# A change to a kernel

A Trainium2 kernel in raw Bass. Each change is traced through the code before it is run; then its result is given, and at the end why.

## The inputs

From the reference program:

~~~python
kernel_name = 'mk_decoder_postln_d1_seqx_r4_98a34b'
~~~

The reference program's inputs, by name, type and shape:

~~~text
x: float32 [4, 512, 256]
ctx_1024: float32 [4, 512, 256]
L0_attn_w_in: float32 [128, 256]
L0_attn_w_out: float32 [256, 128]
L0_attn_w_gate: float32 [256, 256]
L0_attn_b_gate: float32 [256]
L0_attn_log_decay: float32 [64]
L0_attn_frequency: float32 [64]
L0_attn_coupling: float32 [4, 16, 16]
L0_attn_w_mlp1: float32 [1024, 256]
L0_attn_b_mlp1: float32 [1024]
L0_attn_w_mlp2: float32 [256, 1024]
L0_attn_b_mlp2: float32 [256]
L0_attn_ln1_g: float32 [256]
L0_attn_ln1_b: float32 [256]
L0_attn_ln2_g: float32 [256]
L0_attn_ln2_b: float32 [256]
L0_xattn_wq_w: float32 [256, 256]
L0_xattn_wq_b: float32 [256]
L0_xattn_wk_w: float32 [256, 256]
L0_xattn_wk_b: float32 [256]
L0_xattn_wv_w: float32 [256, 256]
L0_xattn_wv_b: float32 [256]
L0_xattn_wo_w: float32 [256, 256]
L0_xattn_wo_b: float32 [256]
L0_ffn_Wr: float32 [48, 256]
L0_ffn_W1: float32 [48, 4, 256, 256]
L0_ffn_b1: float32 [48, 4, 256]
L0_ffn_W2: float32 [48, 4, 256, 64]
L0_ffn_b2: float32 [48, 4, 64]
~~~

## The kernel

This version passes the check below. Parts that the changes do not touch are left out, as marked.

~~~python
from contextlib import ExitStack
import numpy as np
import concourse.bass as bass
from concourse import mybir
F32 = mybir.dt.float32
BF16 = mybir.dt.bfloat16
U32 = mybir.dt.uint32
I32 = mybir.dt.int32
ALU = mybir.AluOpType
ACT = mybir.ActivationFunctionType
AX = mybir.AxisListType
P = 128
B, T, D = 4, 512, 256
TT = T // P
KT = D // P
# ... lines 16 to 19 left out
MLP = 1024
MT = MLP // P
NH, HD = 16, 16
GH = 4
NG = NH // GH
NPC = 3
NPR = 6
SK = NPR * HD
SX = SK + NPC
VW = 32
E, S = 48, 4
M2 = 256
KO = D // S
CAP = int(1.5 * B * T / E)
NP = E // 2
RING = 6
W1C = 2 * KT * S * M2
W2C = 2 * S * (M2 // P) * KO
EPS = 1e-5
NEG = -3.0e38
SHARED = [[(0,), (1,), (2,), (3,)], [(0,), (1,), (2,), (3,)], [(0, 1), (2, 3)], [(0, 1, 2, 3)]]
FIRST = [0, 4, 8, 10]
NSH = 11
SCORED = [[(i, h) for i in tiles for h in range(GH)] for tiles in ((0, 1), (2,), (3,), ())]
PREPARE = {
# ... lines 45 to 72 left out
V_G1, V_B1, V_G2, V_B2, V_BM, V_DEC, V_FRQ = 0, 2, 4, 6, 8, 16, 17
# ... lines 74 to 79 left out
    def now(self, b, k):
        return (b * self.per + (self.per + k)) * self.unit
    def before(self, b, k):
        return (b * self.per + k) * self.unit
def build(nc, x, ctx_in, w_in, w_gate, w_out, coupling, w_mlp1, w_mlp2, w_q, w_kv, w_o, w_r,
# ... lines 85 to 88 left out
    with stack:
        def sb(name, shape, dt=F32):
            return stack.enter_context(nc.sbuf_tensor(name, shape, dt))
        def sem(name):
            return stack.enter_context(nc.semaphore(name))
# ... lines 94 to 97 left out
        signals = []
        PS = stack.enter_context(nc.psum_tensor("PS", [P, 8 * 512], F32))
        def bank(n, k=1):
            return PS[:, n * 512:(n + k) * 512]
        X = sb("X", [P, B * TT, D])
        Y = sb("Y", [P, B * TT, D])
        A = sb("arena", [P, 20992])
        ring_a = sb("ring_a", [P, 3, W1C + W2C])
        ident = sb("ident", [P, P])
        identb = sb("identb", [P, P], BF16)
        cos_t = sb("cos_t", [P, C])
        sin_t = sb("sin_t", [P, C])
        vec = sb("vec", [P, VCOLS])
        row = sb("row", [P, RCOLS])
        wq_s = sb("wq_s", [P, KT, D])
        wkv_s = sb("wkv_s", [P, KT, 2 * D])
        wo_s = sb("wo_s", [P, KT, D])
        wr_s = sb("wr_s", [P, KT, 64])
        stats = sb("stats", [P, TT, 6])
# ... lines 117 to 120 left out
        causal = sb("causal", [P, T], BF16)
        junk = sb("junk", [P, 2, T], BF16)
        Mx = sb("Mx", [P, 2, TT, GH])
        Mr = sb("Mr", [P, TT, GH])
        nst = sb("nst", [P, 2, TT, GH, NPC], BF16)
        zrow = sb("zrow", [P, D])
        smz = sb("smz", [P, 1])
        rden = sb("rden", [P, TT, GH])
        used = [0]
        def carve(n):
            a = used[0]
# ... lines 132 to 141 stand in the diff
        decay = carve(T)
        rot = carve(T)
        rot2 = carve(T)
# ... lines 145 to 178 stand in the diff
        oT2 = yr[:, 2048:3072].rearrange("p (k n) -> p k n", k=KT)
        xs = yr[:, 3072:4096].rearrange("p (t n) -> p t n", t=TT)
        x2T = aT
        LGs = sb("LGs", [64, B, T])
        used[0] = 0
# ... lines 184 to 227 left out
        setup = sem("setup")
# ... lines 229 to 231 left out
        ln1 = signal("ln1", 2 * TT + TT)
        rs1 = signal("rs1", 2)
        xt1 = signal("xt1", 1)
        xe1 = signal("xe1", 2)
        beta = signal("beta", 2)
        rots = signal("rots", 5)
        gpre = signal("gpre", 1)
        gact = signal("gact", 1)
        yrot = signal("yrot", 2)
        hmm = signal("hmm", 1)
        hgs = signal("hgs", 1)
        res = signal("res", 3)
        ln2 = signal("ln2", 3 * TT)
        rs2 = signal("rs2", 2)
        xt2 = signal("xt2", 1)
        xe2 = signal("xe2", 2)
        m1 = signal("m1", MT)
        silu = signal("silu", MT)
        m2 = signal("m2", 1)
        ln3 = signal("ln3", 1 + 3 * TT)
        rs3 = signal("rs3", 2)
        c_in = signal("c_in", 1, 16)
        xs_in = signal("xs_in", 1, 16)
        xob = signal("xob", 1)
# ... lines 256 to 265 left out
        ksa = signal("ksa", 4)
        ksd = signal("ksd", 2)
        qsa = signal("qsa", 2)
        qsd = signal("qsd", 5)
        skt = signal("skt", 2 * NG)
        ske = signal("ske", 2 * NG)
        sqt = signal("sqt", 2 * NG)
        sqe = signal("sqe", 2 * NG)
# ... lines 274 to 324 left out
        vset = sem("vset")
# ... lines 326 to 330 left out
        CONSTS, SETUP, W_ONE = 12, 19, 16 * 13
        x_v = x.rearrange("b (t p) d -> b p t d", p=P)
        ctx_v = ctx_in.rearrange("b (t p) d -> b p t d", p=P)
        out_v = out.rearrange("b (t p) d -> p (b t) d", p=P)
        x2_v = x2_rows.rearrange("(b t p) d -> b p t d", p=P, b=B)
# ... lines 336 to 343 stand in the diff
                prev = None if first else (c, g - 1) if g > 0 else (b, NG - 1)
                then = None if last and g == NG - 1 else (c, g + 1) if g + 1 < NG else (c + 1, 0)
                for j in range(TT):
                    tables = []
                    if not first and not last:
                        tables.append((PREPARE, b + 1))
                        tables.append((FINISH, b))
                    if g == 0:
                        tables.append((ENTER, c))
                    steps = [], [], []
                    for table, batch in tables:
# ... lines 355 to 361 stand in the diff
        def _(sp):
            sp.sem_inc(x_in.s, 16)
            with sp.Fori(0, B) as b:
                sp.wait_ge(x_in.s, x_in.before(b, 1))
                sp.dma_start(X[:, bass.ts(b, TT), :], x_v[b]).then_inc(x_in.s, 16)
            for u in (1, 2):
                sp.dma_start(slot[u], experts[u]).then_inc(w_ring[u].s, 16)
            sp.wait_ge(consts, CONSTS)
            sp.dma_start(sums[B * T:, :].rearrange("(a p) d -> p a d", p=P), wide(zrow[:], B * TT))\
                .then_inc(zsum, 16)
            sp.sem_inc(c_in.s, 16)
            sp.sem_inc(xs_in.s, 16)
            sp.sem_inc(x2o.s, 32)
            def inputs(b):
                sp.wait_ge(ctp.s, ctp.before(b, KT))
                sp.dma_start(ctxb, ctx_v[b]).then_inc(c_in.s, 16)
                sp.wait_ge(ln3.s, ln3.now(b, 1 + 3 * TT))
                sp.wait_ge(xtp.s, xtp.before(b, KT))
                sp.dma_start(xs, X[:, bass.ts(b, TT), :]).then_inc(xs_in.s, 16)
            def outputs(b):
                sp.wait_ge(ln4.s, ln4.now(b, 2 + 3 * TT))
# ... lines 383 to 388 stand in the diff
                outputs(b)
            outputs(B - 1)
            for g in w_ring + b_ring:
                sp.sem_inc(g.s, 16)
            sp.wait_ge(lge.s, lge.now(B - 1, 1))
            sp.dma_start(b1_s, b1).then_inc(b1_in, 16)
            sp.wait_ge(x2o.s, x2o.now(B - 1, 2))
            sp.wait_ge(x2t.s, x2t.now(B - 1, KT))
            for u in range(RING):
                if u not in (1, 2):
                    sp.dma_start(slot[u], experts[u]).then_inc(w_ring[u].s, 16)
                sp.dma_start(b2_s[u], b2[u]).then_inc(b_ring[u].s, 16)
# ... lines 401 to 415 left out
        def _(pool):
# ... lines 417 to 442 left out
            def root(norm, rs, b, k):
                pool.wait_ge(norm.s, norm.now(b, k))
                pool.sem_inc(pool_held, 1)
                pool.tensor_scalar(ve[:], mv[:, :, 1], EPS, None, ALU.add).then_inc(rs.s, 1)
                pool.wait_ge(rs.s, rs.now(b, 1))
                pool.tensor_tensor(rstd[:], ve[:], mhalf[:], ALU.pow).then_inc(rs.s, 1)
            def rotated(b):
                pool.wait_ge(rots.s, rots.now(b, 5))
                pool.wait_ge(hmm.s, hmm.before(b, 1))
                y3 = ysc.rearrange("p (n c) -> p n c", c=C)
                pool.tensor_tensor(yc.rearrange("p (n c) -> p n c", c=C), y3,
                                   wide(cos_t[:], NCH), ALU.mult).then_inc(yrot.s, 1)
                pool.tensor_tensor(ys.rearrange("p (n c) -> p n c", c=C), y3,
                                   wide(sin_t[:], NCH), ALU.mult).then_inc(yrot.s, 1)
            def residual(b):
                pool.wait_ge(hgs.s, hgs.now(b, 1))
# ... lines 459 to 464 stand in the diff
                pool.wait_ge(res.s, res.now(b, 2))
# ... lines 466 to 484 stand in the diff
                xb = X[:, bass.ts(b, TT), :]
                pool.wait_ge(xs_in.s, xs_in.now(b, 1))
                pool.sem_inc(pool_held, 1)
                pool.tensor_tensor(xb, xb, wide(row[:, R_O:R_O + D], TT), ALU.add)\
# ... lines 489 to 554 left out
            for b in range(B):
                tiles = slice(b * TT, (b + 1) * TT)
# ... lines 557 to 569 left out
        def _(dve):
# ... lines 571 to 602 left out
                for t in range(TT):
                    dve.bn_aggr(mv[:, t, :], stats[:, t, :]).then_inc(sig.s, 1)
            def norm(sig, rs, src, dst, first, b, before=None):
# ... lines 606 to 612 stand in the diff
                                      ALU.subtract, ALU.mult).then_inc(sig.s, 1)
# ... lines 614 to 620 stand in the diff
                dve.wait_ge(beta.s, beta.now(b, 1))
                dve.tensor_tensor(rot.rearrange("p (n c) -> p n c", c=C), ps0,
                                  wide(cos_t[:], NCH), ALU.mult).then_inc(rots.s, 1)
                dve.tensor_tensor(rot2.rearrange("p (n c) -> p n c", c=C), ps1,
                                  wide(sin_t[:], NCH), ALU.mult).then_inc(rots.s, 1)
                dve.wait_ge(rots.s, rots.now(b, 2))
                dve.tensor_tensor(rot, rot, rot2, ALU.add).then_inc(rots.s, 1)
                dve.wait_ge(rots.s, rots.now(b, 3))
                dve.wait_ge(yrot.s, yrot.before(b, 2))
                dve.tensor_tensor_scan(ysc[:, ::-1], decay[:, ::-1], rot[:, ::-1], 0.0,
                                       ALU.mult, ALU.add).then_inc(rots.s, 1)
                dve.wait_ge(rots.s, rots.now(b, 4))
                first = ysc.rearrange("p (n c) -> p n c", c=C)[:, 1:, 0]
                dve.tensor_tensor(first, first, ps0[:, :NCH - 1, C - 1], ALU.add)\
                    .then_inc(rots.s, 1)
# ... lines 636 to 663 stand in the diff
                xb = X[:, bass.ts(b, TT), :]
                dve.tensor_tensor(xb, bank(6, 2).rearrange("p (t n) -> p t n", t=TT), xb,
                                  ALU.add).then_inc(ln3.s, 1)
# ... lines 667 to 684 stand in the diff
            def dve_key(b, m):
                dve.wait_ge(kpr.s, kpr.now(b, m + 1))
                dve.wait_ge(ksd.s, ksd.before(b, 2))
                dve.tensor_tensor(kq[:, 512 * m:512 * m + 512].rearrange("p (t n) -> p t n", t=2),
                                  spare(m).rearrange("p (t n) -> p t n", t=2),
                                  wide(row[:, R_K:R_K + D], 2), ALU.add).then_inc(kev.s, 1)
            def dve_split_k(b, k):
                if k == 1:
                    dve.wait_ge(ksa.s, ksa.now(b, 1))
                    dve.tensor_tensor(k_src, k_src, piece(st, 0), ALU.subtract).then_inc(ksd.s, 1)
                elif k == 3:
                    dve.wait_ge(ksa.s, ksa.now(b, 2))
                    dve.wait_ge(ksd.s, ksd.now(b, 1))
# ... lines 698 to 705 left out
            def dve_split_q(b, k):
                if k == 1:
                    dve.wait_ge(qsa.s, qsa.now(b, 1))
                    dve.tensor_tensor(q_src, q_src, piece(stq, 0), ALU.subtract)\
                        .then_inc(qsd.s, 1)
                    for n in (1, 2):
                        dve.tensor_copy(piece(stq, n), piece(stq, 0)).then_inc(qsd.s, 1)
                elif k == 3:
                    dve.wait_ge(qsa.s, qsa.now(b, 2))
                    dve.wait_ge(qsd.s, qsd.now(b, 1))
                    dve.tensor_tensor(piece(stq, 5), q_src, piece(stq, 3), ALU.subtract)\
                        .then_inc(qsd.s, 1)
# ... lines 718 to 723 stand in the diff
                    ins = dve.tensor_tensor(Vb[:, t, 8 * m:8 * m + 8, 0:HD],
                                            spare(m)[:, t * P:(t + 1) * P]
                                            .rearrange("p (h d) -> p h d", d=HD), bias, ALU.add)
                ins.then_inc(vev.s, 1)
            def dve_stack_q(b, n):
                dve.wait_ge(sqt.s, sqt.now(b, n + 1))
                q, m = n // 2, n % 2
                dve.tensor_copy(QTs[0:SK, GH * q:GH * q + GH, 2 * P * m:2 * P * (m + 1)],
                                spare(n).bitcast(BF16)[0:SK, :]
                                .rearrange("p (h n) -> p h n", h=GH)).then_inc(sqe.s, 1)
# ... lines 734 to 789 left out
            def dve_do(steps):
                for name, c, k in steps:
                    if name in dve_steps:
                        dve_steps[name](c, k)
            def dve_slot(b, g, j, prev, then, *steps):
# ... lines 795 to 798 left out
                dve_do(steps[0])
                if then is not None:
                    maxima(*then, SCORED[j][len(SCORED[j]) // 2:])
# ... lines 802 to 808 stand in the diff
            slots(0, dve_slot, first=True)
            with dve.Fori(0, B - 1) as b:
                slots(b, dve_slot)
            slots(B - 1, dve_slot, last=True)
            divide(B - 1, NG - 1)
            dve_do([(name, B - 1, k) for name, k in all_steps(FINISH)])
# ... lines 815 to 897 left out
            for b in range(B):
                xb = X[:, b * TT:(b + 1) * TT, :]
# ... lines 900 to 908 left out
        def _(act):
# ... lines 910 to 921 left out
            act.dma_start(wm2_s, w_mlp2.rearrange("(k p) n -> p k n", p=P)).then_inc(w_mlp, 16)
# ... lines 923 to 931 left out
            act.activation(mag, vec[:, V_DEC:V_DEC + 1], ACT.Sigmoid).then_inc(trig, 1)
            act.wait_ge(setup, 9)
# ... lines 934 to 965 stand in the diff
            def plain(written, read, dst):
                def step(b, k):
                    act.wait_ge(written.s, written.now(b, k + 1))
                    act.activation(dst[:, k, :], spare(k), ACT.Copy).then_inc(read.s, 1)
                return step
            def act_split_k(b, k):
                if k == 0:
                    act.wait_ge(kev.s, kev.now(b, 2))
                    act.wait_ge(skt.s, skt.before(b, 2 * NG))
                    act.activation(piece(st, 0), k_src, ACT.Copy).then_inc(ksa.s, 1)
                elif k == 2:
                    act.wait_ge(ksd.s, ksd.now(b, 1))
                    act.activation(piece(st, 1), k_src, ACT.Copy).then_inc(ksa.s, 1)
                elif k == 4:
                    act.wait_ge(ksa.s, ksa.now(b, 2))
                    act.activation(piece(st, 3, 2), piece(st, 0, 2), ACT.Copy).then_inc(ksa.s, 1)
                    act.activation(piece(st, 5), piece(st, 0), ACT.Copy).then_inc(ksa.s, 1)
            def act_split_q(b, k):
                if k == 0:
                    act.wait_ge(qev.s, qev.now(b, 2))
                    act.wait_ge(sqt.s, sqt.before(b, 2 * NG))
                    act.activation(piece(stq, 0), q_src, ACT.Copy).then_inc(qsa.s, 1)
                elif k == 2:
                    act.wait_ge(qsd.s, qsd.now(b, 1))
                    act.activation(piece(stq, 3), q_src, ACT.Copy).then_inc(qsa.s, 1)
            def act_stack_k(b, n):
                act.wait_ge(skt.s, skt.now(b, n + 1))
                q, m = n // 2, n % 2
                act.activation(KTs[0:SK, GH * q:GH * q + GH, 2 * P * m:2 * P * (m + 1)],
                               spare(n).bitcast(BF16)[0:SK, :]
                               .rearrange("p (h n) -> p h n", h=GH), ACT.Copy).then_inc(ske.s, 1)
            def act_logits(b, k):
                act.wait_ge(lgm.s, lgm.now(b, 1))
                act.activation(LGs[:, b, :], spare(0)[0:64, :], ACT.Copy).then_inc(lge.s, 1)
            def minus_max(b, g):
                for m in range(2):
                    act.wait_ge(ntp.s, ntp.now(b, 2 * g + m + 1))
                    act.activation(QTs[SK:SX, GH * g + 2 * m:GH * g + 2 * m + 2, :],
                                   spare(m).bitcast(BF16)[SK:SX, :]
# ... lines 1005 to 1027 left out
            def act_do(steps):
                for name, c, k in steps:
                    if name in act_steps:
                        act_steps[name](c, k)
            def act_slot(b, g, j, prev, then, *steps):
                if j == 0 and prev is not None:
                    group_out(*prev)
                exponentials(b, g, j)
                act_do(steps[0] + steps[1])
# ... lines 1037 to 1043 stand in the diff
                slots(b, act_slot)
            slots(B - 1, act_slot, last=True)
            group_out(B - 1, NG - 1)
            act_do([(name, B - 1, k) for name, k in all_steps(FINISH)])
# ... lines 1048 to 1090 left out
        def _(pe):
            for g in (xt1, beta, hmm, xt2, m1, m2):
                pe.sem_inc(g.s, g.per)
            pe.wait_ge(w_one, W_ONE)
            for v in range(2):
                mm = pe.matmul(PS[:, v * D:(v + 1) * D], cb_s, wout_s[:, v, :], start=True,
# ... lines 1097 to 1104 stand in the diff
                        mm = pe.transpose(bank(j)[:, t * P:(t + 1) * P],
                                          xn[:, t, j * P:(j + 1) * P], ident[:])
# ... lines 1107 to 1179 stand in the diff
                    pe.wait_ge(*read_by[k % 2])
                read_by[k % 2] = (sig.s, value)
                return spare(k)
            def turned(o, src, k):
                for t in range(TT):
                    mm = pe.transpose(o[:, t * P:(t + 1) * P], src[:, t, k * P:(k + 1) * P],
                                      ident[:])
                return mm
            def pe_context(b, k):
                if k == 0:
                    pe.wait_ge(c_in.s, c_in.now(b, 1))
                turned(take(k, cte, cte.now(b, k + 1)), ctxb, k).then_inc(ctp.s, 1)
# ... lines 1192 to 1195 left out
            def projected(o, xt, w, m):
                for t in range(2):
                    for k in range(KT):
                        mm = pe.matmul(o[:, t * D:(t + 1) * D],
# ... lines 1200 to 1206 left out
            def pe_query(b, m):
                pe.wait_ge(xte.s, xte.now(b, KT))
                projected(take(m, qev, qev.now(b, m + 1)), aT, wq_s, m).then_inc(qpr.s, 1)
            def pe_value(b, m):
                pe.wait_ge(cte.s, cte.now(b, KT))
                o = take(m, vev, vev.now(b, m + 1))
                for t in range(TT):
                    for k in range(KT):
                        mm = pe.matmul(o[:, t * P:(t + 1) * P], cT[:, k, t * P:(t + 1) * P],
                                       wkv_s[:, k, D + m * P:D + (m + 1) * P],
                                       start=(k == 0), stop=(k == KT - 1))
                mm.then_inc(vpr.s, 1)
            def pe_stack(src, done, read, made):
                def step(b, n):
                    if n == 0:
                        for g in made:
                            pe.wait_ge(g.s, g.now(b, g.per))
                    o = take(n, read, read.now(b, n + 1)).bitcast(BF16)
                    for h in range(GH):
                        for t in range(2):
                            mm = pe.transpose(o[0:SK, (2 * h + t) * P:(2 * h + t + 1) * P],
                                              src[:, 2 * (n % 2) + t, GH * (n // 2) + h, :],
                                              identb[:])
                    mm.then_inc(done.s, 1)
                return step
            def scores(b, g, tiles):
                for i, h in tiles:
                    if i == 0 and h == 0:
                        pe.wait_ge(ske.s, ske.now(b, 2 * (g + 1)))
                        pe.wait_ge(sqe.s, sqe.now(b, 2 * (g + 1)))
                    n = g * 16 + i * GH + h
                    pe.wait_ge(mxs.s, mxs.now(b, n - 1) if n >= 2 else mxs.before(b, 64 + n - 1))
                    pe.matmul(bank(n % 2)[:, 0:(i + 1) * P],
# ... lines 1240 to 1242 left out
            def minus_max(b, g):
                pe.wait_ge(mneg.s, mneg.now(b, 4 * (g + 1)))
                for m in range(2):
                    o = take(m, nte, nte.now(b, 2 * g + m + 1)).bitcast(BF16)
                    for h in range(2):
                        for i in range(TT):
                            mm = pe.transpose(o[SK:SX, (TT * h + i) * P:(TT * h + i + 1) * P],
                                              nst[:, g % 2, i, 2 * m + h, :], identb[:])
                    mm.then_inc(ntp.s, 1)
            def shifted(b, g, j):
# ... lines 1253 to 1255 left out
                for n, heads in enumerate(SHARED[j], FIRST[j]):
# ... lines 1257 to 1262 left out
                    for a, h in enumerate(heads):
                        mm = pe.matmul(bank(2 + n % 3)[:, a * w:(a + 1) * w],
# ... lines 1265 to 1268 left out
            def values(b, g, j):
# ... lines 1270 to 1274 left out
                for h in range(GH):
                    mm = pe.matmul(bank(6)[VW * h:VW * (h + 1), j * P:T], Vb[:, j, g * GH + h, :],
# ... lines 1277 to 1279 left out
            def heads_out(b, g):
                pe.wait_ge(oev.s, oev.now(b, g + 1))
                o = take(1, odv, odv.now(b, 2 * g + 2))
                for t in range(TT):
                    mm = pe.transpose(o[:, t * P:(t + 1) * P], oTs[:, t * P:(t + 1) * P], ident[:])
# ... lines 1285 to 1291 left out
            def pe_turn(b, k):
                pe.wait_ge(ln4.s, ln4.now(b, 2 + 3 * TT))
                turned(take(k, x2e, x2e.now(b, k + 1)), x2b, k).then_inc(x2t.s, 1)
            def pe_logits(b, k):
                pe.wait_ge(x2e.s, x2e.now(b, KT))
                o = take(0, lge, lge.now(b, 1))
                for k in range(KT):
                    mm = pe.matmul(o[0:64, :], wr_s[:, k, :], x2T[:, k, :],
                                   start=(k == 0), stop=(k == KT - 1))
                mm.then_inc(lgm.s, 1)
            pe_steps = {"context": pe_context, "query_in": pe_query_in, "key": pe_key,
                        "query": pe_query, "value": pe_value, "heads": pe_heads,
                        "stack_k": pe_stack(st, skt, ske, (ksa, ksd)),
                        "stack_q": pe_stack(stq, sqt, sqe, (qsa, qsd)),
                        "output": pe_output, "turn": pe_turn, "logits": pe_logits}
            def pe_do(steps):
                for name, c, k in steps:
                    if name in pe_steps:
                        pe_steps[name](c, k)
            def pe_slot(b, g, j, prev, then, *steps):
# ... lines 1312 to 1318 left out
                pe_do(steps[0])
                if half:
                    scores(*then, SCORED[j][half:])
                pe_do(steps[1])
                if j == TT - 1 and then is not None:
                    minus_max(*then)
                if j > 0:
                    values(b, g, j - 1)
# ... lines 1327 to 1333 stand in the diff
            slots(0, pe_slot, first=True)
            for k in range(2):
                pe.wait_ge(*read_by[k])
            with pe.Fori(0, B - 1) as b:
                read_by.update({0: (lge.s, lge.before(b, 1)), 1: (x2e.s, x2e.before(b, KT))})
                slots(b, pe_slot)
            read_by.update({0: (lge.s, lge.now(B - 2, 1)), 1: (x2e.s, x2e.now(B - 2, KT))})
# ... lines 1341 to 1350 left out
            def tokens(p, u, r):
                pe.wait_ge(gathered[u], 16 * (r + 1))
                pe.wait_ge(xge.s, xge.before(p, 1))
                for k in range(KT):
                    mm = pe.transpose(bank(0)[:, k * P:(k + 1) * P],
                                      xg[u][:, k * P:(k + 1) * P], ident[:])
                mm.then_inc(xgt.s, 1)
            def first(p, u, r):
                pe.wait_ge(xge.s, xge.now(p, 1))
                pe.wait_ge(w_ring[u].s, w_ring[u].now(r, 1))
                for n in range(2):
                    pe.wait_ge((hea, hed)[n].s, (hea, hed)[n].before(p, 1))
                    for k in range(KT):
                        for e in range(2):
                            mm = pe.matmul(bank(1 + n)[CAP * e:CAP * (e + 1), :],
# ... lines 1366 to 1369 left out
            def across(p):
                for a in range(2):
                    pe.wait_ge((hea, hed)[a].s, (hea, hed)[a].now(p, 1))
                    pe.wait_ge(hbs.s, hbs.before(p, a + 1))
                    for c in range(4):
                        n = 4 * a + c
                        mm = pe.transpose(bank(3 + a)[:, c * P:(c + 1) * P],
                                          HB[:, n * P:(n + 1) * P], ident[:])
                    mm.then_inc(htm.s, 1)
            def second(p, u, r):
# ... lines 1380 to 1385 left out
                for sl in range(S):
                    for m in range(M2 // P):
                        c = sl * (M2 // P) + m
                        for e in range(2):
                            mm = pe.matmul(y[CAP * e:CAP * (e + 1), sl * KO:(sl + 1) * KO],
# ... lines 1391 to 1456 left out
~~~

## The check

Each version is built for the chip and then run in the instruction-level simulator with its race detector on. The run must end, and the outputs must be finite and agree with the reference within bounds. A version can fail by a data race, a semaphore race, a deadlock, NaN or inf, wrong values, a read of memory that it has not written, or a refusal by the build. The simulator fills memory that was never written with NaN and refuses most reads of bytes that still belong to an earlier tile.

## Change 1, to the kernel above

~~~diff
--- before.py
+++ after.py
@@ -132,10 +132,14 @@
             used[0] += n
             assert used[0] <= 20992, used
             return A[:, a:a + n]
+        wm1_s = carve(KT * MLP).rearrange("p (k n) -> p k n", k=KT)
+        wm2_s = carve(MT * D).rearrange("p (k n) -> p k n", k=MT)
+        hid = carve(MT * T).rearrange("p (k n) -> p k n", k=MT)
+        xT2 = carve(KT * T).rearrange("p (k n) -> p k n", k=KT)
+        xn = carve(TT * D).rearrange("p (t n) -> p t n", t=TT)
+        mlp_end = used[0]
         wi_s = carve(KT * 256).rearrange("p (k n) -> p k n", k=KT)
         wg_s = carve(KT * D).rearrange("p (k n) -> p k n", k=KT)
-        wm1_s = carve(KT * MLP).rearrange("p (k n) -> p k n", k=KT)
-        wm2_s = carve(MT * D).rearrange("p (k n) -> p k n", k=MT)
         wc_s = carve(2 * D).rearrange("p (k n) -> p k n", k=2)
         wout_s = carve(2 * D).rearrange("p (k n) -> p k n", k=2)
         cb_s = carve(P)
@@ -145,34 +149,33 @@
         ysc = carve(T)
         yc = carve(T)
         ys = carve(T)
-        xT = carve(KT * T).rearrange("p (k n) -> p k n", k=KT)
+        xT1 = carve(KT * T).rearrange("p (k n) -> p k n", k=KT)
         gz = carve(TT * D).rearrange("p (t n) -> p t n", t=TT)
         hg = carve(TT * D).rearrange("p (t n) -> p t n", t=TT)
-        hid = carve(MT * T).rearrange("p (k n) -> p k n", k=MT)
         ph_i = carve(C).bitcast(I32)
         ph = carve(C)
         ph_n = carve(C)
         ph_m = carve(C)
         mag = carve(1)
-        xn = carve(TT * D).rearrange("p (t n) -> p t n", t=TT)
         used[0] = 0
+        KTs = carve(NH * T // 2).bitcast(BF16).rearrange("p (h n) -> p h n", h=NH)
+        QTs = carve(NH * T // 2).bitcast(BF16).rearrange("p (h n) -> p h n", h=NH)
+        pbs = carve(2 * GH * T)
+        pb = [pbs[:, n * GH * T:(n + 1) * GH * T].rearrange("p (h n) -> p h n", h=GH)
+              for n in range(2)]
+        oTs = carve(T)
+        assert used[0] >= mlp_end
         cT = carve(KT * T).rearrange("p (k n) -> p k n", k=KT)
         aT = carve(KT * T).rearrange("p (k n) -> p k n", k=KT)
         kq = carve(TT * D)
         Vb = carve(TT * NH * VW).rearrange("p (t h v) -> p t h v", t=TT, h=NH)
         st = carve(TT * NH * SK // 2).bitcast(BF16).rearrange("p (t h s) -> p t h s", t=TT, h=NH)
-        KTs = carve(NH * T // 2).bitcast(BF16).rearrange("p (h n) -> p h n", h=NH)
-        QTs = carve(NH * T // 2).bitcast(BF16).rearrange("p (h n) -> p h n", h=NH)
-        pbs = carve(2 * GH * T)
-        pb = [pbs[:, n * GH * T:(n + 1) * GH * T].rearrange("p (h n) -> p h n", h=GH)
-              for n in range(2)]
         over = ring_a[:, 0, :]
         stq = over[:, 0:TT * NH * SK // 2].bitcast(BF16)\
             .rearrange("p (t h s) -> p t h s", t=TT, h=NH)
         qt = over[:, TT * NH * SK // 2:TT * NH * SK // 2 + TT * D]
         x2b = over[:, TT * NH * SK // 2 + TT * D:TT * NH * SK // 2 + 2 * TT * D]\
             .rearrange("p (t n) -> p t n", t=TT)
-        oTs = carve(T)
         yr = Y[:, :, :].rearrange("p a d -> p (a d)")
         ctxb = yr[:, 0:1024].rearrange("p (t n) -> p t n", t=TT)
         otok = yr[:, 1024:2048].rearrange("p (t n) -> p t n", t=TT)
@@ -336,8 +339,9 @@
         sums_v = sums.rearrange("(a b t p) d -> a b p t d", p=P, b=B, a=2)
         def wide(ap, n):
             return ap.unsqueeze(1).to_broadcast([ap.shape[0], n, ap.shape[1]])
+        spare_banks = [5, 7]
         def spare(k):
-            return bank((5, 7)[k % 2])
+            return bank(spare_banks[k % 2])
         def slots(b, do, first=False, last=False):
             for g in ([0] if first else range(1, NG) if last else [1, 2, 3, 0]):
                 c = b + 1 if g == 0 and not first else b
@@ -355,7 +359,8 @@
                         for n, names in enumerate(table.get((g, j), steps[:0])):
                             steps[n].extend((name, batch, k) for name, k in names)
                     do(c, g, j, prev, then, *steps)
-        def all_steps(table):
+        def all_steps(table, groups=range(NG)):
+            table = {at: lists for at, lists in table.items() if at[0] in groups}
             return [step for lists in table.values() for names in lists for step in names]
         block = stack.enter_context(nc.Block())
         @block.sync
@@ -383,6 +388,7 @@
                 sp.dma_start(x2_v[b], x2b).then_inc(x2o.s, 16)
                 sp.dma_start(sums_v[0, b], x2b).then_inc(x2o.s, 16)
             sp.wait_ge(ln2.s, ln2.now(B - 1, 3 * TT))
+            sp.wait_ge(res.s, res.now(B - 1, 3))
             inputs(0)
             with sp.Fori(0, B - 1) as b:
                 inputs(b + 1)
@@ -459,6 +465,8 @@
                 pool.sem_inc(pool_held, 1)
                 xb, yb = X[:, bass.ts(b, TT), :], Y[:, bass.ts(b, TT), :]
                 pool.tensor_tensor(yb, xb, hg, ALU.add).then_inc(res.s, 1)
+            def ahead(b):
+                xb, yb = X[:, bass.ts(b, TT), :], Y[:, bass.ts(b, TT), :]
                 pool.wait_ge(res.s, res.now(b, 1))
                 pool.sem_inc(pool_held, 1)
                 pool.tensor_tensor(xb, xb, yb, ALU.add).then_inc(res.s, 1)
@@ -466,19 +474,25 @@
                 pool.sem_inc(pool_held, 1)
                 pool.tensor_tensor(xb, xb, wide(row[:, R_M2:R_M2 + D], TT), ALU.add)\
                     .then_inc(res.s, 1)
+            def recurrence(b):
+                root(ln1, rs1, b, 2 * TT)
+                rotated(b)
+                residual(b)
+                root(ln2, rs2, b, 2 * TT)
+                ahead(b)
             pool.wait_ge(w_one, W_ONE)
-            root(ln1, rs1, 0, 2 * TT)
-            with pool.Fori(1, B) as b:
-                root(ln1, rs1, b, 2 * TT)
-                rotated(b - 1)
-                residual(b - 1)
-            rotated(B - 1)
-            residual(B - 1)
-            root(ln2, rs2, 0, 2 * TT)
+            recurrence(0)
             with pool.Fori(0, B - 1) as b:
-                root(ln2, rs2, b + 1, 2 * TT)
+                recurrence(b + 1)
                 root(ln3, rs3, b, 1 + 2 * TT)
+            pool.wait_ge(hmm.s, hmm.now(B - 1, 1))
+            pool.memset(Vb, 0.0).then_inc(vset, 1)
+            pool.wait_ge(vset, 1)
+            pool.memset(Vb[:, :, :, HD:HD + 1], 1.0).then_inc(vset, 1)
             root(ln3, rs3, B - 1, 1 + 2 * TT)
+            pool.wait_ge(m2.s, m2.now(B - 1, 1))
+            pool.wait_ge(rs3.s, rs3.now(B - 1, 2))
+            pool.memset(KTs[SK:SX, :, :], 1.0).then_inc(vset, 1)
             for g in (xob, msk, rs4):
                 pool.sem_inc(g.s, g.per)
             def with_bias(b):
@@ -606,7 +620,7 @@
                 tile = lambda t: src[:, first + t, :]
                 dve.wait_ge(rs.s, rs.now(b, 2))
                 if before is not None:
-                    dve.wait_ge(before.s, before.before(b, 1))
+                    dve.wait_ge(*before)
                 for t in range(TT):
                     dve.tensor_scalar(dst(t), tile(t),
                                       mv[:, t, 0:1], rstd[:, t:t + 1],
@@ -614,7 +628,7 @@
             def ln_in(b):
                 dve.wait_ge(x_in.s, x_in.now(b, 1))
                 statistics(ln1, X, b * TT, b, 0)
-                norm(ln1, rs1, X, lambda t: xn[:, t, :], b * TT, b, xt1)
+                norm(ln1, rs1, X, lambda t: xn[:, t, :], b * TT, b, (xt2.s, xt2.before(b, 1)))
             def rotate(b):
                 ps0 = bank(2).rearrange("p (n c) -> p n c", c=C)
                 ps1 = bank(3).rearrange("p (n c) -> p n c", c=C)
@@ -636,28 +650,19 @@
             def gate_in(b):
                 dve.wait_ge(beta.s, beta.now(b, 2))
                 dve.wait_ge(hgs.s, hgs.before(b, 1))
-                dve.tensor_tensor(gz, bank(4, 2).rearrange("p (t n) -> p t n", t=TT),
+                dve.tensor_tensor(gz, bank(6, 2).rearrange("p (t n) -> p t n", t=TT),
                                   wide(row[:, R_GATE:R_GATE + D], TT), ALU.add)\
                     .then_inc(gpre.s, 1)
             def gate_out(b):
                 dve.wait_ge(gact.s, gact.now(b, 1))
                 dve.wait_ge(hmm.s, hmm.now(b, 1))
                 dve.wait_ge(res.s, res.before(b, 1))
-                dve.tensor_tensor(hg, bank(6, 2).rearrange("p (t n) -> p t n", t=TT), gz,
+                dve.tensor_tensor(hg, bank(2, 2).rearrange("p (t n) -> p t n", t=TT), gz,
                                   ALU.mult).then_inc(hgs.s, 1)
-            ln_in(0)
-            with dve.Fori(1, B) as b:
-                ln_in(b)
-                rotate(b - 1)
-                gate_in(b - 1)
-                gate_out(b - 1)
-            rotate(B - 1)
-            gate_in(B - 1)
-            gate_out(B - 1)
             def ln_mid(b):
                 dve.wait_ge(res.s, res.now(b, 1))
                 statistics(ln2, Y, b * TT, b, 0)
-                norm(ln2, rs2, Y, lambda t: xn[:, t, :], b * TT, b, xt2)
+                norm(ln2, rs2, Y, lambda t: xn[:, t, :], b * TT, b, (xt1.s, xt1.now(b, 1)))
             def ln_out(b):
                 dve.wait_ge(res.s, res.now(b, 3))
                 dve.wait_ge(m2.s, m2.now(b, 1))
@@ -667,18 +672,19 @@
                 dve.wait_ge(ln3.s, ln3.now(b, 1))
                 statistics(ln3, X, b * TT, b, 1)
                 norm(ln3, rs3, X, lambda t: X[:, b * TT + t, :], b * TT, b)
-            ln_mid(0)
+            def recurrence(b):
+                ln_in(b)
+                rotate(b)
+                gate_in(b)
+                gate_out(b)
+                ln_mid(b)
+            recurrence(0)
             with dve.Fori(0, B - 1) as b:
-                ln_mid(b + 1)
+                recurrence(b + 1)
                 ln_out(b)
-            ln_out(B - 1)
             for g in (kev, qev, vev, ksd, qsd, sqe, mxs, mneg, odv, ln4):
                 dve.sem_inc(g.s, g.per)
-            dve.wait_ge(ln3.s, ln3.now(B - 1, 1 + 3 * TT))
-            dve.memset(Vb, 0.0).then_inc(vset, 1)
-            dve.wait_ge(vset, 1)
-            dve.memset(Vb[:, :, :, HD:HD + 1], 1.0).then_inc(vset, 1)
-            dve.memset(KTs[SK:SX, :, :], 1.0).then_inc(vset, 1)
+            dve.wait_ge(res.s, res.now(B - 1, 1))
             piece = lambda m, n, k=1: m.rearrange("p t h s -> p (t h) s")[:, :, n * HD:(n + k) * HD]
             k_src = kq.rearrange("p (a d) -> p a d", d=HD)
             q_src = qt.rearrange("p (a d) -> p a d", d=HD)
@@ -718,6 +724,7 @@
                     dve.tensor_copy(piece(stq, 4), piece(stq, 3)).then_inc(qsd.s, 1)
             def dve_value(b, m):
                 dve.wait_ge(vpr.s, vpr.now(b, m + 1))
+                dve.wait_ge(vset, 2)
                 dve.wait_ge(pvs.s, pvs.before(b, 2 * TT * (m + 1)))
                 bias = row[:, R_V + P * m:R_V + P * m + P].rearrange("p (h d) -> p h d", d=HD)
                 for t in range(TT):
@@ -802,7 +809,11 @@
                     if j == 2:
                         negate(*then)
                 dve_do(steps[1] + steps[2])
-            dve_do([(name, 0, k) for name, k in all_steps(PREPARE)])
+            spare_banks[:] = 0, 1
+            dve_do([(name, 0, k) for name, k in all_steps(PREPARE, [1])])
+            ln_out(B - 1)
+            dve_do([(name, 0, k) for name, k in all_steps(PREPARE, [2, 3])])
+            spare_banks[:] = 5, 7
             for tiles in SCORED:
                 maxima(0, 0, tiles)
             negate(0, 0)
@@ -934,32 +945,37 @@
             act.activation(sin_t[:], rot[:, 0:C], ACT.Sin).then_inc(trig, 1)
             act.wait_ge(setup, 16)
             act.activation(cos_t[:], rot[:, C:2 * C], ACT.Sin).then_inc(trig, 1)
-            def turned(xt, xe, used, g, be, b):
+            def turned(xT, xt, xe, used, g, be, b):
                 act.wait_ge(xt.s, xt.now(b, 1))
-                act.wait_ge(used[0].s, used[0].before(b, used[1]))
+                act.wait_ge(*used)
                 for k in range(KT):
                     act.activation(xT[:, k, :], bank(k), ACT.Identity, bias=vec[:, be + k:be + k + 1],
                                    scale=vec[:, g + k:g + k + 1]).then_inc(xe.s, 1)
-            with act.Fori(0, B) as b:
-                turned(xt1, xe1, (beta, 2), V_G1, V_B1, b)
+            def turned_1(b):
+                turned(xT1, xt1, xe1, (beta.s, beta.before(b, 2)), V_G1, V_B1, b)
+            def turned_2(b):
+                turned(xT2, xt2, xe2, (m1.s, m1.before(b, MT)), V_G2, V_B2, b)
+            def sigmoid(b):
                 act.wait_ge(gpre.s, gpre.now(b, 1))
                 act.activation(gz, gz, ACT.Sigmoid).then_inc(gact.s, 1)
-            act.wait_ge(beta.s, beta.now(B - 1, 2))
-            turned(xt2, xe2, (m1, MT), V_G2, V_B2, 0)
-            def hidden(b):
-                for m in range(MT):
+            def hidden(b, tiles):
+                for m in tiles:
                     act.wait_ge(m1.s, m1.now(b, m + 1))
                     act.wait_ge(m2.s, m2.before(b, 1))
-                    act.activation(hid[:, m, :], bank(2 + m % 4), ACT.Silu,
+                    act.activation(hid[:, m, :], bank(4 + m % 2), ACT.Silu,
                                    bias=vec[:, V_BM + m:V_BM + m + 1]).then_inc(silu.s, 1)
+            turned_1(0)
+            sigmoid(0)
+            turned_2(0)
             with act.Fori(0, B - 1) as b:
-                hidden(b)
-                turned(xt2, xe2, (m1, MT), V_G2, V_B2, b + 1)
-            hidden(B - 1)
+                hidden(b, range(6))
+                turned_1(b + 1)
+                hidden(b, range(6, MT))
+                sigmoid(b + 1)
+                turned_2(b + 1)
             for g in (cte, xte, ksa, qsa, ske, nte, exq, oev, o2e, x2e, lge):
                 act.sem_inc(g.s, g.per)
-            act.wait_ge(m2.s, m2.now(B - 1, 1))
-            act.wait_ge(ln3.s, ln3.now(B - 1, 1 + 3 * TT))
+            act.wait_ge(res.s, res.now(B - 1, 1))
             piece = lambda m, n, k=1: m.rearrange("p t h s -> p (t h) s")[:, :, n * HD:(n + k) * HD]
             k_src = kq.rearrange("p (a d) -> p a d", d=HD)
             q_src = qt.rearrange("p (a d) -> p a d", d=HD)
@@ -1037,7 +1053,13 @@
                 if j == TT - 1 and then is not None:
                     minus_max(*then)
                 act_do(steps[2])
-            act_do([(name, 0, k) for name, k in all_steps(PREPARE)])
+            spare_banks[:] = 0, 1
+            hidden(B - 1, range(4))
+            early = all_steps(PREPARE, [1])
+            act_do([(name, 0, k) for name, k in early[:4]])
+            hidden(B - 1, range(4, MT))
+            act_do([(name, 0, k) for name, k in early[4:] + all_steps(PREPARE, [2, 3])])
+            spare_banks[:] = 5, 7
             minus_max(0, 0)
             slots(0, act_slot, first=True)
             with act.Fori(0, B - 1) as b:
@@ -1097,8 +1119,8 @@
                                stop=True)
             mm.then_inc(wc_mm, 1)
             pe.wait_ge(consts, CONSTS)
-            def turn(ln, xe, xt, b):
-                pe.wait_ge(xe.s, xe.before(b, KT))
+            def turn(ln, xt, b, read):
+                pe.wait_ge(*read)
                 for t in range(TT):
                     pe.wait_ge(ln.s, ln.now(b, 2 * TT + t + 1))
                     for j in range(KT):
@@ -1107,73 +1129,64 @@
                 mm.then_inc(xt.s, 1)
             def project(b):
                 pe.wait_ge(xe1.s, xe1.now(b, KT))
-                pe.wait_ge(rots.s, rots.before(b, 5))
+                pe.wait_ge(hgs.s, hgs.before(b, 1))
                 for v in range(2):
                     for k in range(KT):
-                        mm = pe.matmul(bank(2 + v), wi_s[:, k, v * P:(v + 1) * P], xT[:, k, :],
+                        mm = pe.matmul(bank(2 + v), wi_s[:, k, v * P:(v + 1) * P], xT1[:, k, :],
                                        start=(k == 0), stop=(k == KT - 1))
                 mm.then_inc(beta.s, 1)
-                pe.wait_ge(gpre.s, gpre.before(b, 1))
+                pe.wait_ge(ln3.s, ln3.before(b - 1, 1) if not isinstance(b, int) else 1)
                 for t in range(TT):
                     for k in range(KT):
-                        mm = pe.matmul(PS[:, 4 * 512 + t * D:4 * 512 + (t + 1) * D],
-                                       xT[:, k, t * P:(t + 1) * P], wg_s[:, k, :],
+                        mm = pe.matmul(PS[:, 6 * 512 + t * D:6 * 512 + (t + 1) * D],
+                                       xT1[:, k, t * P:(t + 1) * P], wg_s[:, k, :],
                                        start=(k == 0), stop=(k == KT - 1))
                 mm.then_inc(beta.s, 1)
             def mix(b):
                 pe.wait_ge(yrot.s, yrot.now(b, 2))
-                pe.wait_ge(hgs.s, hgs.before(b, 1))
                 for t in range(TT):
                     for k, y in enumerate((yc, ys)):
-                        mm = pe.matmul(PS[:, 6 * 512 + t * D:6 * 512 + (t + 1) * D],
+                        mm = pe.matmul(PS[:, 2 * 512 + t * D:2 * 512 + (t + 1) * D],
                                        y[:, t * P:(t + 1) * P], wc_s[:, k, :],
                                        start=(k == 0), stop=(k == 1))
                 mm.then_inc(hmm.s, 1)
-            pe.wait_ge(setup, SETUP)
-            turn(ln1, xe1, xt1, 0)
-            project(0)
-            with pe.Fori(1, B) as b:
-                turn(ln1, xe1, xt1, b)
-                mix(b - 1)
-                project(b)
-            mix(B - 1)
-            def expand(b):
+            def expand(b, tiles):
                 pe.wait_ge(xe2.s, xe2.now(b, KT))
-                for m in range(MT):
-                    if m < 4:
-                        pe.wait_ge(silu.s, silu.before(b, m + 5))
-                    else:
-                        pe.wait_ge(silu.s, silu.now(b, m - 3))
+                for m in tiles:
+                    pe.wait_ge(silu.s, silu.before(b, MT + m - 1) if m < 2 else silu.now(b, m - 1))
                     for k in range(KT):
-                        mm = pe.matmul(bank(2 + m % 4), wm1_s[:, k, m * P:(m + 1) * P],
-                                       xT[:, k, :], start=(k == 0), stop=(k == KT - 1))
+                        mm = pe.matmul(bank(4 + m % 2), wm1_s[:, k, m * P:(m + 1) * P],
+                                       xT2[:, k, :], start=(k == 0), stop=(k == KT - 1))
                     mm.then_inc(m1.s, 1)
-            def shrink(b):
+            def shrink(b, tiles):
                 pe.wait_ge(silu.s, silu.now(b, MT))
-                pe.wait_ge(ln3.s, ln3.before(b, 1))
-                for t in range(TT):
+                for t in tiles:
                     for m in range(MT):
                         mm = pe.matmul(PS[:, 6 * 512 + t * D:6 * 512 + (t + 1) * D],
                                        hid[:, m, t * P:(t + 1) * P], wm2_s[:, m, :],
                                        start=(m == 0), stop=(m == MT - 1))
-                mm.then_inc(m2.s, 1)
+                if t == TT - 1:
+                    mm.then_inc(m2.s, 1)
+            pe.wait_ge(setup, SETUP)
+            turn(ln1, xt1, 0, (xe1.s, KT))
+            project(0)
+            mix(0)
+            turn(ln2, xt2, 0, (xe1.s, xe1.now(0, KT)))
             pe.wait_ge(w_mlp, 32)
-            pe.wait_ge(xe1.s, xe1.now(B - 1, KT))
-            turn(ln2, xe2, xt2, 0)
-            pe.wait_ge(gpre.s, gpre.now(B - 1, 1))
-            pe.wait_ge(rots.s, rots.now(B - 1, 5))
             with pe.Fori(0, B - 1) as b:
-                expand(b)
-                turn(ln2, xe2, xt2, b + 1)
-                shrink(b)
-            expand(B - 1)
-            shrink(B - 1)
+                expand(b, range(6))
+                turn(ln1, xt1, b + 1, (xe2.s, xe2.now(b, KT)))
+                project(b + 1)
+                expand(b, range(6, MT))
+                pe.wait_ge(gpre.s, gpre.now(b + 1, 1))
+                shrink(b, [0])
+                mix(b + 1)
+                shrink(b, [1, 2])
+                turn(ln2, xt2, b + 1, (xe1.s, xe1.now(b + 1, KT)))
+                shrink(b, [3])
             for g in (ctp, xtp, kpr, qpr, vpr, skt, sqt, smm, ntp, stm, pvs, otp, o2t, omm, x2t, lgm):
                 pe.sem_inc(g.s, g.per)
             pe.wait_ge(w_att, 16 * 5)
-            pe.wait_ge(silu.s, silu.now(B - 1, MT))
-            pe.wait_ge(ln3.s, ln3.now(B - 1, 1))
-            pe.wait_ge(vset, 3)
             read_by = {0: None, 1: None}
             def take(k, sig, value):
                 if read_by[k % 2] is not None:
@@ -1327,7 +1340,23 @@
                 if j == TT - 1:
                     values(b, g, j)
                 pe_do(steps[2])
-            pe_do([(name, 0, k) for name, k in all_steps(PREPARE)])
+            spare_banks[:] = 0, 1
+            early = all_steps(PREPARE, [1])
+            expand(B - 1, range(4))
+            read_by.update({k: (xe2.s, xe2.now(B - 1, KT)) for k in range(2)})
+            pe_do([(name, 0, k) for name, k in early[:4]])
+            expand(B - 1, range(4, MT))
+            pe_do([(name, 0, k) for name, k in early[4:]])
+            pe.wait_ge(ln3.s, ln3.now(B - 2, 1))
+            shrink(B - 1, range(TT))
+            pe_do([(name, 0, k) for name, k in all_steps(PREPARE, [2, 3])])
+            for k in range(2):
+                pe.wait_ge(*read_by[k])
+            pe.wait_ge(silu.s, silu.now(B - 1, MT))
+            pe.wait_ge(ln3.s, ln3.now(B - 1, 1))
+            read_by.update({0: None, 1: None})
+            spare_banks[:] = 5, 7
+            pe.wait_ge(vset, 3)
             for tiles in SCORED:
                 scores(0, 0, tiles)
             minus_max(0, 0)
~~~

### Trace

1. The hunks, in order.
- Arena: `wm1_s`, `wm2_s`, `hid`, new `xT2` and `xn` move to the front; `xT` becomes `xT1`; `KTs`, `QTs`, `pbs`, `oTs` lead the second layout.
- `spare` reads a mutable `spare_banks`; `all_steps` filters by group.
- Sync waits `res.now(3,3)` before `inputs(0)`.
- Pool: `ahead` is split off; one fused loop; it takes over the memsets of `Vb` and `KTs` (`vset`).
- DVE: `norm` takes explicit waits; the gate moves to banks 6-7, mix to 2-3; fused loop; `dve_value` waits `vset` 2; `ln_out(3)` sits between PREPARE group 1 and groups 2-3.
- ACT: `hidden` reads banks 4-5; fused loop; tail interleaved with PREPARE on banks 0-1.
- PE: new waits in `turn`, `project`, `expand`; `shrink` split by tile; tail interleaved.

2. Space, in words of 4 bytes. `mlp_end` = 2048+2048+4096+1024+1024 = 10240. First layout: `wi_s` to `cb_s` 10240-12416, `decay` to 12928, `rot` 13440, `rot2` 13952, `ysc` 14464, `yc` 14976, `ys` 15488, `xT1` 16512, `gz` 17536, `hg` 18560, then 4C+1. C is left out; 2432 words remain. Second layout: `KTs` 0-4096, `QTs` to 8192, `pbs` 12288, `oTs` 12800, `cT` 13824, `aT` 14848, `kq` 15872, `Vb` 17920, `st` 20992. That is 83968 bytes, equal to the arena, and both asserts hold.

3. Starting values. `now(b,k)` = (b+1)·per+k, `before(b,k)` = b·per+k. Is `ln3` ≥ 1 available in `project(0)`? The old `shrink(0)` waited for `ln3.before(0,1)` = 1, and the diff removes no `sem_inc` between the DVE phases, so the pre-increment lies in the left-out opening lines. The same argument covers `silu` and `xe2` on ACT. `(xe1.s, KT)` = 2 equals the old `before(0,KT)`.

4. Banks 0-1. `turn(ln1, b+1)` waits `xe2.now(b,2)`, the end of `turned_2(b)`; `turn(ln2, b+1)` waits `xe1.now(b+1,2)`. Each write follows ACT's read.

5. `xn`, `xT1`, `xT2`, `hid`. `ln_in(b)` waits `xt2.before(b,1)` = b+1: 1 from the pre-increment at b=0, 2 at b=1, which is `turn(ln2,0)`. `ln_mid(b)` waits `xt1.now(b,1)`. `turned_1(1)` waits `beta` 4 = `now(0,2)`. `turned_2(1)` waits `m1` 16, all of `expand(0)`; `turned_2(0)` writes `xT2` before `expand(0)` passes `xe2.now(0,2)`. `hidden(b)` waits `m2.before(b,1)`, raised only on tile 3 of `shrink(b-1)`. The Trainium skill, "TensorE: Matmul & The Clock Gate", states that matmuls finish in program order, so that increment covers tiles 0-2.

6. Banks 2-3. Can mix overwrite what `rotate` still reads? `mix` waits `yrot.now(b,2)`, and `rotated` waits `rots.now(b,5)`, the last read of `ps0`. `project(b+1)` waits `hgs.before(b+1,1)` = b+2 = `hgs.now(b,1)`, the read in `gate_out(b)`.

7. Banks 4-5. For b=1: m=0 waits `silu` 15, the seventh activation of batch 0 (m=6, bank 4); m=1 waits 16 (m=7, bank 5); m=2 waits `now(1,1)` = 17 (m=0). Bank parity matches each time.

8. Banks 6-7. The gate matmuls of `project(b+1)` wait `ln3.before(b,1)`: 1, 14, 27 for b = 0, 1, 2, and 14 is the add in `ln_out(0)`. `shrink(b,[0])` follows `gpre.now(b+1,1)`. Tile 0's group ends before tile 1's `start` clears the bits of bank 6, and mix goes to other banks. `shrink(3)` follows `ln3.now(2,1)` = 40; `gpre.now(3,1)` was waited for in trip 2.

9. Is there a cycle in a trip? Trip b: PE `expand(0..5)` alternates with ACT `hidden(0..5)`; `ln_in(b+1)`, pool root, `turn`, `turned_1`, `project`, `expand(6,7)` with `hidden(6,7)`; `rotate`, `gate_in`, `sigmoid`; `shrink[0]`, `mix`, `gate_out`, `residual`, `ln_mid`, `turn`, `shrink[3]`, `ln_out(b)`. Pool's roots run ln1(b+1), ln2(b+1), ln3(b), the order DVE uses, so `mv` and `rstd` serve one norm at a time. Every wait points backwards in this list.

10. Y aliases. `xs` is Y batch 3, and `ahead(3)` now reads `yb` after the ln2 root. The new `res.now(3,3)` = 15 on sync orders the DMA behind it; `ctxb` (batch 0) is covered by the same wait.

11. Removed waits on DVE and ACT (`ln3.now(3,13)`, `m2.now(3,1)`). Early writers are `cT`, `aT`, `kq`, `st`, over `decay` through `mag`. Both engines wait `res.now(3,1)` = 13, which follows `hgs`, `hmm`, `yrot`, `rots` and `beta` of batch 3, and is itself the last read of `hg`. None of these buffers starts below 12800, so `wm1_s`, `wm2_s`, `hid`, `xT2` stay intact.

12. `Vb` (15872-17920) covers `xT1`, `gz` and part of `hg`. Pool has passed `hgs.now(3,1)` in `residual` and `res.now(3,1)` in `ahead` before the memset. The two memsets have `wait_ge(vset, 1)` between them. Both operands are SBUF, legal for GpSimd. `dve_value` waits for 2. Could the third increment supply that 2? It is issued only after `rs3.now(3,2)`, raised by pool instructions later than the second memset; "GPSIMD Engine Reference" says each core works its instructions in FIFO order and completion joins all eight.

13. `KTs` lies over `wm1_s` and `wm2_s`, `QTs` over `hid`. The pool memset of rows 96:99 waits `m2.now(3,1)`, and PE waits `vset` 3 before `scores`. `act_stack_k` and `dve_stack_q` wait `skt` and `sqt`; if those PE steps are in groups 2-3 they are issued after `shrink(3)` and matmul order closes it. `PREPARE` is left out, so their group, and whether it has group 0 entries, cannot be read. `pb` and `oTs` are written after scores.

14. Spare banks in the tail. The first `take` waits `xe2.now(3,2)`, the last read of banks 0-1. Each engine sets 0, 1 and restores 5, 7 within its own function. Before `scores` writes `bank(n % 2)`, PE waits both `read_by` entries. Bank 5 is freed by `silu.now(3,8)`, banks 6-7 by `ln3.now(3,1)`.

15. Tail progress. PE and ACT cut at the same `early[:4]`. `expand` m=4 waits `silu.now(3,3)`, given by `hidden(3, range(4))`. Sync's `ctp.before(0,2)` comes from PE's `sem_inc` right after its loop. `vset` 2 precedes pool's wait on `ln_out(3)`, so DVE's group 1 is not held by it. `shrink(3)` needs `silu` 40, which ACT gives before `early[4:]`. `ln_out(3)` needs `m2`, which PE raises without waiting on it.

16. Weighing. The printed lines show no unordered access, no ambiguous wait and no cycle, and the arena fits exactly. The riskiest new access is the DMA into `xs` over Y batch 3, closed by `sp.wait_ge(res.s, res.now(B - 1, 3))`; next is the write of `KTs` over the MLP weights, closed for the memset by `m2.now(B - 1, 1)`. What remains open rests on the unprinted `PREPARE` table. The version is expected to pass.

Verdict before the run: it passes the check (chance of passing: 73 in 100).

### Result

The version failed with a data race.

~~~text
RaceCondition: Serialization hazard (Pool instruction with Q7 core 0 writing SBUF partitions 96-111 then Pool instruction with Q7 core 6 writing SBUF partitions 96-111): the earlier instruction is Pool instruction #65 and engine Pool is only synchronized with Pool instructions through #64 when the current instruction issues; two Q7 cores both reading, or both writing, the same 16 SBUF partitions at the same time can corrupt data and hang the Pool engine (seen on trn2 hardware). Make the Pool engine wait for the earlier instruction's completion before it issues the current one.
Earlier instruction:
I-425 :  PL Memset wait:S[rs3]>=10 out=[dt.bfloat16@arena_set+4030464:[[41984, 3], [1, 8192]]] mode=Const constant=16256  update:S[vset]++1
Current instruction:
I-431 :  PL TensorTensor out=[dt.float32@X_set:[[4096, 128], [1, 1024]]] in=[dt.float32@X_set:[[4096, 128], [1, 1024]], dt.float32@row_set+1280:[[1536, 128], [0, 4], [1, 256]]] op=AluOpType.add  update:S[xob]++1
~~~

## Trying a fix

The message names two Pool writes on SBUF partitions 96-111. The earlier, I-425, Pool instruction #65, is `pool.memset(KTs[SK:SX, :, :], 1.0)`: offset 4030464 = 96·41984, so it starts at partition 96. Q7 cores count from an operand's start partition, so core 0 takes it. The current one, I-431, is the `xb` plus `row` add raising `xob`; it spans 128 partitions, so core 6 writes 96-111. Pool is synchronized only through #64: the memset waits `rs3` >= 10, but nothing waits for the memset. The change moved it from DVE to Pool. Pool must wait for its completion before the next Pool compute: `vset` 3, directly behind the memset, covers every successor. The other printed Pool operands in the change span all partitions.

~~~diff
--- before.py
+++ after.py
@@ -494,4 +494,5 @@
             pool.wait_ge(rs3.s, rs3.now(B - 1, 2))
             pool.memset(KTs[SK:SX, :, :], 1.0).then_inc(vset, 1)
+            pool.wait_ge(vset, 3)
             for g in (xob, msk, rs4):
                 pool.sem_inc(g.s, g.per)
~~~

The third `vset` increment comes from the memset itself, so reaching 3 proves its write has landed before the `xob` add issues. The memset needs only `m2` and `rs3`, neither held by later Pool work, so no cycle appears. The increments of `xob`, `msk` and `rs4` come slightly later but still occur. The main risk is a second fault in the attention phase, resting on the unprinted `PREPARE` table. Chance of passing: 85 in 100.

The patched version passed the check.

The run confirms that one Pool wait cures the fault; the patched version was not run on a chip. "nothing waits for the memset" is false as written: PE has `pe.wait_ge(vset, 3)`; no printed Pool line waited. That `ve` and `rstd` span all partitions rests on left-out declarations. The patch gives up overlap of the memset with the increments of `xob`, `msk` and `rs4`; the wait could stand after that loop.

## Why change 1 failed

The message supplies the deciding rule: two Q7 cores must not both read, or both write, the same 16 partitions at once, even when the bytes lie in different tensors. Order between the data is therefore not enough; the Pool instructions themselves need it. Before the change the memset ran on DVE, so this pair of Pool instructions did not exist. The message reports corruption and hangs on trn2; this kernel was not run on a chip.

The trace in hindsight. Step 13 stopped too early, with a sentence that is true but not enough: "The pool memset of rows 96:99 waits `m2.now(3,1)`, and PE waits `vset` 3 before `scores`." It checked who came before the memset and who reads its bytes, but not the next Pool instruction on other bytes of the same partitions.

Step 12 cited "GPSIMD Engine Reference" of the Trainium skill for per-core order and passed over its warning that consecutive Pool instructions are no barrier between cores. Step 16 then drew the false conclusion, "The printed lines show no unordered access". The wait it names, `m2.now(B - 1, 1)`, does order the memset behind the reads of the MLP weights, but it says nothing of the Pool instruction that follows.

One small correction to step 12: `Vb` starts at 15872 and `xT1` at 15488, so `Vb` covers only part of `xT1`. The sentence in step 16, "What remains open rests on the unprinted `PREPARE` table", was false too: the memset and the add of the failing pair are both printed, and the patched version passes with that table unchanged.

To carry over. When an instruction is moved to Pool, compare the start partitions of its operands with those of the Pool instructions before and after it. Where they make different Q7 cores both read, or both write, the same 16 partitions, even in different tensors, check that Pool is synchronized with the completion of the earlier instruction before it issues the later one.
